# Gated cross-attention followed by a mixture-of-experts feed-forward over 16 batches

A Trainium2 kernel in raw Bass, and a series of changes to it. Each change is traced through the code, then its result is given.

The kernel runs in stages, among them `scores_stage`, `mix_stage` and `ffn_stage`, each of which takes its SBUF tensors from its own ExitStack, while `keep` holds what must outlive a stage. Within a stage the sync engine moves rows between DRAM and double or triple buffers, the tensor engine multiplies high and low parts into PSUM, and the scalar, vector and gpsimd engines make those parts and the norms. `ffn_stage` runs 72 routed tiles between early and late shared-expert tiles and adds the weighted expert rows to each output row in `combine`. The first and last steps of the loops over batches and tiles are peeled as Python integers, and the middle steps run under `Fori`. Within a stage, order between engines and transfers comes from counted semaphores: one per compute instruction and 16 per transfer.

## The inputs

The reference program's inputs, by name, type and shape:

~~~text
x: float32 [16, 256, 512]
ctx_2048: float32 [16, 256, 512]
g_xattn: float32 [1]
g_ffn: float32 [1]
L0_xattn_Wh: float32 [4, 128, 128]
L0_xattn_wg_w: float32 [512, 512]
L0_xattn_wo_w: float32 [512, 512]
L0_xattn_gn_gamma: float32 [512]
L0_xattn_gn_beta: float32 [512]
L0_ffn_gate_w: float32 [8, 512]
L0_ffn_expert_gate: float32 [8, 352, 512]
L0_ffn_expert_up: float32 [8, 352, 512]
L0_ffn_expert_down: float32 [8, 512, 352]
L0_ffn_shared_gate: float32 [704, 512]
L0_ffn_shared_up: float32 [704, 512]
L0_ffn_shared_down: float32 [512, 704]
~~~

## The kernel

This version passes the check below. Parts that the changes do not touch are left out, as marked.

~~~python
import numpy as np
import concourse.bass as bass
from concourse import mybir
from contextlib import ExitStack
F32, F32R, BF16, I32 = mybir.dt.float32, mybir.dt.float32r, mybir.dt.bfloat16, mybir.dt.int32
ALU = mybir.AluOpType
ACT = mybir.ActivationFunctionType
AX = mybir.AxisListType
P = 128
B, S, DIM = 16, 256, 512
H, HD = 4, 128
NT = B * S // P
KC = DIM // P
E, INT = 8, 352
NB = E + 2
IP = 384
IC = IP // P
NJ = 2 * B * S // P + E
EF = 2
NC = KC + IC
TA = 2 * (E - EF)
PAD = INT - (IC - 1) * P
LN_EPS, GN_EPS = 1e-5, 1e-3
def wait(e, sem, count):
    if isinstance(count, int) and count <= 0:
        return
    e.wait_ge(sem, count)
# ... lines 28 to 30 left out
def pairs(e, n, peel, step):
    for t in range(peel):
        step(t, t % 2)
    with e.Fori(0, (n - 2 * peel) // 2) as i:
        step(2 * i + peel, 0)
        step(2 * i + peel + 1, 1)
    for t in range(n - peel, n):
        step(t, t % 2)
def is_between(t, lo, hi):
    return not isinstance(t, int) or lo <= t < hi
EXW = 2 * (KC * 2 * INT + IC * DIM)
# ... lines 42 to 51 left out
def scores_stage(nc, io, keep):
    ctx = ExitStack()
    with ctx:
        def sb(name, shape, dt):
            return ctx.enter_context(nc.sbuf_tensor(name, shape, dt))
        def pb(name, shape):
            return ctx.enter_context(nc.psum_tensor(name, shape, F32))
        def sem(name):
            return ctx.enter_context(nc.semaphore(name))
# ... lines 61 to 64 left out
        xt_lo = sb("xt_lo", [P, 2, 2, KC, P], F32R)
        ct_in = sb("ct_in", [P, 2, H, S], F32)
        ct_hi = sb("ct_hi", [P, 2, H, S], F32R)
        ct_lo = sb("ct_lo", [P, 2, H, S], F32R)
        q_hi = sb("q_hi", [P, H, S], F32R)
        q_lo = sb("q_lo", [P, H, S], F32R)
        w_out = keep["w_out"]
        wg_hi = sb("wg_hi", [P, KC, DIM], F32R)
        wg_lo = sb("wg_lo", [P, KC, DIM], F32R)
        g_hi = sb("g_hi", [P, H, HD], F32R)
        g_lo = sb("g_lo", [P, H, HD], F32R)
        wht = sb("wht", [P, H, HD], F32)
        zeros = sb("zeros", [P, DIM], BF16)
        stats = sb("stats", [P, 2, 2, 6], F32)
        mv = sb("mv", [P, 2, 2, 2], F32)
        sd = sb("sd", [P, 2, 2], F32)
        rstd = sb("rstd", [P, 2, 2], F32)
        eps = sb("eps", [P, 1], F32)
        decay = sb("decay", [P, 3, DIM], F32)
        wg_in = sb("wg_in", [P, KC, DIM], F32)
        masked = wg_in
        stage = sb("stage", [P, 2, 2 * INT], F32)
        parts = sb("parts", [P, 2, 2, 2 * INT], BF16)
        s_ps = pb("s_ps", [P, 3, DIM])
        t_ps = pb("t_ps", [P, 2, DIM])
# ... lines 90 to 97 left out
        chain, var_ready, sd_ready, xn_ready = sem("chain"), sem("var_ready"), sem("sd_ready"), sem("xn_ready")
        xt_made, xt_high, xt_low = sem("xt_made"), sem("xt_high"), sem("xt_low")
        q_made, q_high, q_low = sem("q_made"), sem("q_high"), sem("q_low")
        ct_high, ct_low = sem("ct_high"), sem("ct_low")
        gate_made, gate_relu, s_added = sem("gate_made"), sem("gate_relu"), sem("s_added")
        a_ready, a_high, upper_set = sem("a_ready"), sem("a_high"), sem("upper_set")
        gates_loaded, wht_loaded, s_abs, a_split, mix_loaded, mix_high = sem("gates_loaded"), sem("wht_loaded"), sem("s_abs"), sem("a_split"), sem("mix_loaded"), sem("mix_high")
        stage_loaded = [sem("stage_loaded0"), sem("stage_loaded1")]
        parts_store = [sem("parts_store0"), sem("parts_store1")]
        pool_chain, tanh_done, passed = sem("pool_chain"), sem("tanh_done"), sem("passed")
        block = ctx.enter_context(nc.Block())
        def bank(t, i):
            return t[:, i, :]
# ... lines 111 to 115 left out
        def _(sp):
            sp.dma_start(wht[:, :, :], io["wht"]).then_inc(wht_loaded, 16)
            sp.dma_start(x_in[:, 0, :, :], io["x_batch"](0)).then_inc(x_loaded[0], 16)
            sp.dma_start(ident[:, :], io["ident"]).then_inc(consts_in, 16)
            sp.dma_start(wg_in[:, :, :], io["wg"]).then_inc(wg_loaded, 16)
            def step(b, k):
                if not (isinstance(b, int) and b == 0):
                    wait(sp, xn_ready, b - 1)
                    sp.dma_start(x_in[:, k, :, :], io["x_batch"](b)).then_inc(x_loaded[k], 16)
                wait(sp, ct_low, b - 1)
                sp.dma_start(ct_in[:, k, :, :], io["ct_batch"](b)).then_inc(ct_loaded[k], 16)
                if isinstance(b, int) and b == 0:
                    sp.dma_start(gates[:, 0:2], io["gates"]).then_inc(gates_loaded, 16)
                if isinstance(b, int) and b == 1:
                    sp.dma_start(decay[:, :, :], io["decay"]).then_inc(decay_loaded, 16)
                    sp.dma_start(keep["wh"][:, :, :], io["wh"]).then_inc(mix_loaded, 16)
                    for n in range(2):
                        sp.dma_start(keep["c_in"][:, n, :, :], io["c_batch"](n)).then_inc(mix_loaded, 16)
            pairs(sp, B, 2, step)
        @block.scalar
        def _(act):
            act.wait_ge(eps_set, 1)
            def root(b, k):
                act.wait_ge(var_ready, b + 1)
                act.activation(sd[:, k, :], mv[:, k, :, 1], ACT.Sqrt, bias=eps[:, 0:1]).then_inc(sd_ready, 1)
            def xt_high_part(b, k):
                for q in range(2):
                    act.wait_ge(xt_made, 2 * b + q + 1)
                    wait(act, gate_made, 2 * b - 2)
                    act.activation(xt_hi[:, k, q, :, :], bank(t_ps, q).rearrange("p (k t) -> p k t", k=KC),
                                   ACT.Copy).then_inc(xt_high, 1)
            def ct_high_part(b, k):
                act.wait_ge(ct_loaded[k], 16 * (b // 2) + 16 if isinstance(b, int) else (b - k) * 8 + 16)
                wait(act, s_added, b - 1)
                act.activation(ct_hi[:, k, :, :], ct_in[:, k, :, :], ACT.Copy).then_inc(ct_high, 1)
            def gate_out(b, q):
                act.wait_ge(gate_made, 2 * b + q + 1)
                wait(act, gate_store[q], 16 * b)
                act.activation(w_out[:, q, :], w_ps[:, :], ACT.Relu).then_inc(gate_relu, 1)
                act.wait_ge(gate_relu, 2 * b + q + 1)
                act.dma_start(io["gate_tile"](b, q), w_out[:, q, :]).then_inc(gate_store[q], 16)
            root(0, 0)
            act.wait_ge(g_made, 1)
# ... lines 159 to 164 left out
            def step(b, k):
                if isinstance(b, int) and b == B - 2:
                    act.wait_ge(mix_loaded, 48)
                    for n in ("wh", "c_in"):
                        high = keep[{"wh": "wh_hi", "c_in": "c_hi"}[n]]
                        flat = [t[:, :, :] if n == "wh" else t[:, :, :, :] for t in (high, keep[n])]
                        act.activation(flat[0], flat[1], ACT.Copy).then_inc(mix_high, 1)
                for i in range(2):
                    act.wait_ge(q_made, 2 * b + i + 1)
                    wait(act, s_added, b)
                    act.activation(q_hi[:, 2 * i:2 * i + 2, :], bank(q_ps, i).rearrange("p (h s) -> p h s", h=2),
                                   ACT.Copy).then_inc(q_high, 1)
                if is_between(b, 0, B - 1):
                    xt_high_part(b + 1, 1 - k)
                    ct_high_part(b + 1, 1 - k)
                if is_between(b, 0, B - 2):
                    root(b + 2, k)
                if isinstance(b, int) and b == B - 1:
                    gate_out(B - 2, 1)
                else:
                    gate_out(b, 0)
                if not isinstance(b, int) or b < B - 2:
                    gate_out(b, 1)
            pairs(act, B, 2, step)
            act.wait_ge(gates_loaded, 16)
            act.activation(gates[:, 2:4], gates[:, 0:2], ACT.Tanh).then_inc(tanh_done, 1)
            act.wait_ge(s_added, B)
            for i in range(3):
                act.activation(masked[:, i, :], bank(s_ps, i), ACT.Abs).then_inc(s_abs, 1)
            gate_out(B - 1, 0)
            for i in range(3):
                act.wait_ge(a_ready, i + 1)
                act.activation(a_part(at_hi, i), masked_part(i), ACT.Copy).then_inc(a_high, 1)
            gate_out(B - 1, 1)
        @block.vector
        def _(dve):
            links = [0]
            def link(ins):
                links[0] += 1
                ins.then_inc(chain, 1)
                dve.wait_ge(chain, links[0])
            dve.memset(eps[:, :], LN_EPS).then_inc(eps_set, 1)
            dve.memset(zeros[:, :], 0.0).then_inc(zero_set, 1)
            def moments(b, k, n):
# ... lines 209 to 225 left out
            def xt_low_part(b, k):
                for q in range(2):
                    dve.wait_ge(xt_high, 2 * b + q + 1)
                    dve.tensor_tensor(xt_lo[:, k, q, :, :], bank(t_ps, q).rearrange("p (k t) -> p k t", k=KC),
                                      xt_hi[:, k, q, :, :].bitcast(F32), ALU.subtract).then_inc(xt_low, 1)
            def ct_low_part(b, k):
                dve.wait_ge(ct_high, b + 1)
                dve.tensor_tensor(ct_lo[:, k, :, :], ct_in[:, k, :, :], ct_hi[:, k, :, :].bitcast(F32),
                                  ALU.subtract).then_inc(ct_low, 1)
            moments(0, 0, 0)
            normalise(0, 0, 0)
            dve.wait_ge(g_high, 1)
            dve.tensor_tensor(g_lo[:, :, :], bank(q_ps, 0).rearrange("p (h d) -> p h d", h=H),
                              g_hi[:, :, :].bitcast(F32), ALU.subtract).then_inc(g_split, 1)
            xt_low_part(0, 0)
            moments(1, 1, 2)
            normalise(1, 1, 2)
            dve.wait_ge(wg_high, 1)
            dve.tensor_tensor(wg_lo[:, :, :], wg_in[:, :, :], wg_hi[:, :, :].bitcast(F32),
                              ALU.subtract).then_inc(wg_split, 1)
            ct_low_part(0, 0)
            def step(b, k):
                if is_between(b, 0, B - 2):
                    moments(b + 2, k, 2 * b + 4)
                for i in range(2):
                    dve.wait_ge(q_high, 2 * b + i + 1)
                    dve.tensor_tensor(q_lo[:, 2 * i:2 * i + 2, :], bank(q_ps, i).rearrange("p (h s) -> p h s", h=2),
                                      q_hi[:, 2 * i:2 * i + 2, :].bitcast(F32), ALU.subtract).then_inc(q_low, 1)
                if is_between(b, 0, B - 1):
                    xt_low_part(b + 1, 1 - k)
                    ct_low_part(b + 1, 1 - k)
                if is_between(b, 0, B - 2):
                    normalise(b + 2, k, 2 * b + 4)
                if isinstance(b, int) and b == B - 2:
                    dve.wait_ge(mix_high, 2)
                    dve.tensor_tensor(keep["wh_lo"][:, :, :], keep["wh"][:, :, :], keep["wh_hi"][:, :, :].bitcast(F32),
                                      ALU.subtract)
                    for n in range(2):
                        dve.tensor_tensor(keep["c_lo"][:, n, :, :], keep["c_in"][:, n, :, :],
                                          keep["c_hi"][:, n, :, :].bitcast(F32), ALU.subtract)
# ... lines 266 to 268 left out
            for i in range(3):
                m = masked[:, i, :]
                dve.wait_ge(s_abs, i + 1)
                link(dve.tensor_tensor(m, m, decay[:, i, :], ALU.mult))
                dve.tensor_scalar(m, m, 1.0, None, ALU.max).then_inc(a_ready, 1)
            for i in range(3):
                dve.wait_ge(a_high, i + 1)
# ... lines 276 to 278 left out
        def _(pool):
            links = [0]
            def link(ins):
                links[0] += 1
                ins.then_inc(pool_chain, 1)
                pool.wait_ge(pool_chain, links[0])
            pool.memset(at_hi[:, :, 1, 0:P].bitcast(F32), 1.0).then_inc(upper_set, 1)
            pool.memset(at_lo[:, :, 1, 0:P].bitcast(F32), 0.0).then_inc(upper_set, 1)
            shared_weights(pool, io, keep, stage, parts, stage_loaded, parts_store, link)
# ... lines 288 to 313 left out
            def step(b, k):
                pe.wait_ge(xt_high, 2 * b + 2)
                pe.wait_ge(xt_low, 2 * b + 2)
                for i in range(2):
                    wait(pe, q_low, 2 * b + i - 1)
                    for h in (2 * i, 2 * i + 1):
                        out = q_ps[:, i, (h % 2) * S:(h % 2 + 1) * S]
                        for n, (g, a) in enumerate(((g_hi, xt_hi), (g_hi, xt_lo), (g_lo, xt_hi))):
                            mm = pe.matmul(out, g[:, h, :], a[:, k, :, h, :], start=(n == 0), stop=(n == 2))
                    mm.then_inc(q_made, 1)
                if is_between(b, 0, B - 1):
                    turn(b + 1, 1 - k)
                if isinstance(b, int) and b == 0:
                    pe.wait_ge(wg_split, 1)
                if isinstance(b, int) and b == B - 1:
                    gate(B - 2, 1 - k, 1)
                else:
                    gate(b, k, 0)
                pe.wait_ge(q_high, 2 * b + 2)
                pe.wait_ge(q_low, 2 * b + 2)
                pe.wait_ge(ct_high, b + 1)
                pe.wait_ge(ct_low, b + 1)
                for h in range(H):
                    for kt in range(2):
                        out = s_ps[:, h // 2, (h % 2) * S:(h % 2 + 1) * S] if kt == 0 else s_ps[:, 2, h * P:(h + 1) * P]
                        for c, a in ((ct_hi, q_hi), (ct_hi, q_lo), (ct_lo, q_hi)):
                            mm = pe.matmul(out, c[:, k, h, kt * P:(kt + 1) * P], a[:, h, kt * P:S], start=False,
                                           stop=False, skip_group_check=True)
                mm.then_inc(s_added, 1)
                if isinstance(b, int) and b == B - 1:
                    gate(b, k, 0)
                if not (isinstance(b, int) and b == B - 2):
                    gate(b, k, 1)
# ... lines 347 to 379 left out
def mix_stage(nc, io, keep):
    ctx = ExitStack()
    with ctx:
        def sb(name, shape, dt):
            return ctx.enter_context(nc.sbuf_tensor(name, shape, dt))
        def pb(name, shape):
            return ctx.enter_context(nc.psum_tensor(name, shape, F32))
        def sem(name):
            return ctx.enter_context(nc.semaphore(name))
# ... lines 389 to 459 left out
            def step(b, k):
                if is_between(b, 0, B - 1):
                    wait(sp, z_ready, 2 * b)
                    sp.dma_start(w_in[:, 1 - k, :, :], io["gate_batch"](b + 1)).then_inc(w_loaded[1 - k], 16)
                if is_between(b, 0, B):
                    wait(sp, x1_ready, 2 * b - 2)
                    sp.dma_start(x_in[:, k, :, :], io["x_batch"](b)).then_inc(x_loaded[k], 16)
                if is_between(b, 0, B - 2):
                    wait(sp, c_low, b - 1)
                    sp.dma_start(c_in[:, k, :, :], io["c_batch"](b + 2)).then_inc(c_loaded[k], 16)
                if isinstance(b, int) and b == B:
                    sp.wait_ge(xt_store[0], 16 * (B - 3))
                    sp.dma_start(keep["xt_parts"][:, 0, :, :], io["xt_row"](0)).then_inc(keep["xt_loaded"][0], 16)
                if is_between(b - 2, 0, B):
                    stores(b - 2, 1)
                    for q in range(2):
                        sp.wait_ge(xt_low, 2 * (b - 2) + q + 1)
                        sp.dma_start(io["xt_tile"](b - 2, q), xt16[:, q, :, :]).then_inc(xt_store[q], 16)
                if is_between(b - 1, 0, B):
                    stores(b - 1, 0)
            batches(sp, step)
        @block.scalar
        def _(act):
# ... lines 483 to 487 left out
            def u_high_part(b):
                for i in range(2):
                    act.wait_ge(u_made, 2 * b + i + 1)
                    wait(act, o_made, 2 * b)
                    act.activation(u_hi[:, 2 * i:2 * i + 2, :], u_ps[:, i, :].rearrange("p (h s) -> p h s", h=2),
                                   ACT.Copy).then_inc(u_high, 1)
            def norm_o(b, q):
                act.wait_ge(o_var, 2 * b + q + 1)
                act.activation(o_sd[:, q:q + 1], o_mv[:, q, 1:2], ACT.Sqrt, bias=eps[:, 1:2]).then_inc(o_root, 1)
                act.wait_ge(o_scale, 2 * b + q + 1)
                wait(act, z_ready, 2 * b + q - 1)
                act.activation(nrm[:, q, :], o_ps[:, q, :], ACT.Identity, bias=o_rstd[:, q, 1:2],
                               scale=o_rstd[:, q, 0:1]).then_inc(n_ready, 1)
            def norm_x(b, q):
                act.wait_ge(x_var, 2 * b + q + 1)
                act.activation(x_sd[:, q:q + 1], x_mv[:, q, 1:2], ACT.Sqrt, bias=eps[:, 0:1]).then_inc(x_root, 1)
                act.wait_ge(x_scale, 2 * b + q + 1)
                wait(act, xt_made, 2 * b + q - 1)
                wait(act, xn_store[q], 16 * b)
                act.activation(xn[:, q, :], x1[:, q, :], ACT.Identity, bias=x_rstd[:, q, 1:2],
                               scale=x_rstd[:, q, 0:1]).then_inc(xn_ready, 1)
            u_high_part(0)
            act.wait_ge(wo_in, 16)
            act.activation(wo_hi[:, :, :], wo[:, :, :], ACT.Copy).then_inc(weights_high, 1)
            def step(b, k):
                if is_between(b - 2, 0, B):
                    norm_x(b - 2, 1)
                if is_between(b, 0, B):
                    norm_o(b, 0)
                    norm_o(b, 1)
                if is_between(b - 1, 0, B):
                    for q in range(2):
                        act.wait_ge(zt_made, 2 * (b - 1) + q + 1)
                        wait(act, y_made, 2 * (b - 2) + q + 1)
                        act.activation(zt_hi[:, q, :, :], y_ps[:, q, :].rearrange("p (k t) -> p k t", k=KC),
                                       ACT.Copy).then_inc(zt_high, 1)
                if is_between(b, 0, B - 1):
                    u_high_part(b + 1)
                if is_between(b - 2, 0, B):
                    for q in range(2):
                        act.wait_ge(xt_made, 2 * (b - 2) + q + 1)
                        wait(act, xt_low, 2 * (b - 2) + q - 1)
                        act.activation(xt[:, q, :], t_ps[:, q, :], ACT.Copy).then_inc(xt_copied, 1)
                if is_between(b - 2, 0, B):
                    for q in range(2):
                        act.wait_ge(xt_copied, 2 * (b - 2) + q + 1)
                        wait(act, xt_store[q], 16 * (b - 2))
                        act.activation(xt16[:, q, 0, :], xt[:, q, :], ACT.Copy).then_inc(xt_high, 1)
                if is_between(b, 0, B - 2):
                    c_high_part(b + 2, k)
                if is_between(b - 1, 0, B):
                    norm_x(b - 1, 0)
            batches(act, step)
        @block.vector
        def _(dve):
            dve.memset(eps[:, 0:1], LN_EPS).then_inc(eps_set, 1)
            dve.memset(eps[:, 1:2], GN_EPS).then_inc(eps_set, 1)
            LINKS = 2
            def norm(src, stats, mv, sd, rstd, var, root, scale, n, i, q):
# ... lines 547 to 557 left out
            def residual(b, q, n):
                dve.wait_ge(y_made, 2 * b + q + 1)
                dve.wait_ge(x_loaded[kof(b, q)], xcount(b))
                wait(dve, x1_store[q], 16 * b)
                wait(dve, xn_ready, 2 * b + q - 1)
                dve.scalar_tensor_tensor(out=x1[:, q, :], in0=y_ps[:, q, :], scalar=gates[:, 2:3],
# ... lines 564 to 572 left out
            def u_low_part(b):
                for i in range(2):
                    dve.wait_ge(u_high, 2 * b + i + 1)
                    dve.tensor_tensor(u_lo[:, 2 * i:2 * i + 2, :], u_ps[:, i, :].rearrange("p (h s) -> p h s", h=2),
                                      u_hi[:, 2 * i:2 * i + 2, :].bitcast(F32), ALU.subtract).then_inc(u_low, 1)
            u_low_part(0)
            dve.wait_ge(weights_high, 1)
            dve.tensor_tensor(wo_lo[:, :, :], wo[:, :, :], wo_hi[:, :, :].bitcast(F32),
                              ALU.subtract).then_inc(weights_split, 1)
            def step(b, k):
                if is_between(b - 2, 0, B):
                    parity[0] = k
                    residual(b - 2, 1, LINKS * links_before(b, 0))
                if is_between(b, 0, B):
                    norm_o(b, 0, LINKS * links_before(b, 1))
                    norm_o(b, 1, LINKS * links_before(b, 2))
                if is_between(b - 3, 0, B):
                    keep_logits(b - 3)
                if is_between(b - 1, 0, B):
                    for q in range(2):
                        dve.wait_ge(zt_high, 2 * (b - 1) + q + 1)
                        dve.tensor_tensor(zt_lo[:, q, :, :], y_ps[:, q, :].rearrange("p (k t) -> p k t", k=KC),
                                          zt_hi[:, q, :, :].bitcast(F32), ALU.subtract).then_inc(zt_low, 1)
                if is_between(b, 0, B - 1):
                    u_low_part(b + 1)
                if is_between(b - 2, 0, B):
                    for q in range(2):
                        dve.wait_ge(xt_high, 2 * (b - 2) + q + 1)
                        dve.tensor_tensor(xt16[:, q, 1, :], xt[:, q, :], xt16[:, q, 0, :],
                                          ALU.subtract).then_inc(xt_low, 1)
                if is_between(b - 1, 0, B):
                    parity[0] = 1 - k
                    residual(b - 1, 0, LINKS * links_before(b, 3))
            def keep_logits(b):
                for q in range(2):
                    dve.wait_ge(r_made, 2 * b + q + 1)
                    dve.tensor_copy(logits_of(b, q), t_ps[:, q, 0:E]).then_inc(r_kept, 1)
            def logits_of(b, q):
                t = 2 * b + q
                return logits[:, t, :] if isinstance(t, int) else logits[:, bass.ds(t, 1), :].rearrange("p a e -> p (a e)")
            def links_before(b, part):
                if not isinstance(b, int):
                    return 4 * b - 3 + part
# ... lines 616 to 625 left out
        def _(pool):
            def c_low_part(b, k):
                pool.wait_ge(c_high, b - 1)
                pool.tensor_tensor(c_lo[:, k, :, :], c_in[:, k, :, :], c_hi[:, k, :, :].bitcast(F32),
                                   ALU.subtract).then_inc(c_low, 1)
            pool.wait_ge(consts_in, 96)
            def step(b, k):
                if is_between(b, 0, B):
                    for q in range(2):
                        i = 2 * b + q
                        pool.wait_ge(n_ready, i + 1)
                        pool.tensor_tensor(nrm[:, q, :], nrm[:, q, :], affine[:, 0, :], ALU.mult).then_inc(pool_chain, 1)
                        pool.wait_ge(pool_chain, 2 * i + 1)
                        pool.tensor_tensor(nrm[:, q, :], nrm[:, q, :], affine[:, 1, :], ALU.add).then_inc(pool_chain, 1)
                        pool.wait_ge(pool_chain, 2 * i + 2)
                        pool.wait_ge(w_loaded[k], (b - k) * 8 + 16)
                        wait(pool, zt_made, i - 3)
                        pool.tensor_tensor(z[:, k, q, :], nrm[:, q, :], w_in[:, k, q, :], ALU.mult).then_inc(z_ready, 1)
                if is_between(b, 0, B - 2):
                    c_low_part(b + 2, k)
            batches(pool, step)
# ... lines 647 to 710 left out
def ffn_stage(nc, io, keep):
    ctx = ExitStack()
    with ctx:
        def sb(name, shape, dt):
            return ctx.enter_context(nc.sbuf_tensor(name, shape, dt))
        def pb(name, shape):
            return ctx.enter_context(nc.psum_tensor(name, shape, F32))
        def sem(name):
            return ctx.enter_context(nc.semaphore(name))
# ... lines 720 to 774 left out
        row_ready = sem("row_ready")
        block = ctx.enter_context(nc.Block())
        UA = 2 * TA
        USES = [len(range(i, NC, 3)) for i in range(3)]
        def unit_of(t, late):
            return 2 * t + (NJ if late else 0)
        def shared_steps(e, late, step):
            first, n = (TA, NT - TA) if late else (0, TA)
            for t in range(first, first + 2):
                step(t, t % 2)
            with e.Fori(0, (n - 4) // 2) as i:
                step(2 * i + first + 2, 0)
                step(2 * i + first + 3, 1)
            for t in range(first + n - 2, first + n):
                step(t, t % 2)
        def late_pairs(e, pair):
            n = (NT - TA) // 2
            pair(0)
            pair(1)
            with e.Fori(0, n - 3) as i:
                pair(i + 2)
            pair(n - 1)
        CUTS = (((0, 1), (1, 2), (2, 3), (3, 4)), ((4, 5), (5, 7), (7, 7), (7, 7)))
        def inside(t, late, d):
            return not isinstance(t, int) or (TA if late else 0) <= t + d < (NT if late else TA)
        def chunk(y, c):
            x = y + EF
            n, width = chunk_shape(c)
            halves = [ex[0:n, x, part_start(p, c):part_start(p, c) + width] if isinstance(x, int) else
                      ex[0:n, bass.ds(x, 1), part_start(p, c):part_start(p, c) + width].rearrange("p a n -> p (a n)")
                      for p in range(2)]
            return rows[0:n, c % 3, 0:width], chunk_in_dram(io, x, c), *halves
        @block.sync
        def _(sp):
            def load_xt(t, k, late):
                if late and isinstance(t, int) and t < TA + 2:
                    sp.wait_ge(gu_made, UA + NJ - 1 + t - TA)
                else:
                    wait(sp, gu_made, unit_of(t, late) - 2)
                sp.dma_start(xt[:, k, :, :], io["xt_row"](t)).then_inc(xt_loaded[k], 16)
            def load_acc(t, k):
                wait(sp, acc_store[k], (t - k) * 8)
                sp.dma_start(acc[:, k, :], io["x1_row"](t)).then_inc(acc_loaded[k], 16)
            def store_acc(t, k):
                sp.wait_ge(acc_ready, t + 1)
                sp.dma_start(io["acc_row"](t), acc[:, k, :]).then_inc(acc_store[k], 16)
            def load_row(m, k):
                wait(sp, row_ready, m - 2)
                sp.dma_start(row_in[:, k, :], io["acc_row"](m)).then_inc(row_loaded[k], 16)
            def store_out(m, k):
                sp.wait_ge(row_ready, m + 1)
                sp.dma_start(io["out_row"](m), out_row[:, k, :]).then_inc(out_store[k], 16)
            def load_chunk(y, c):
                buf, dram, _, _ = chunk(y, c)
                wait(sp, chunk_low, NC * y + (c - 2 if c > 2 else 0))
                sp.dma_start(buf, dram).then_inc(chunk_loaded[c % 3], 16)
            for s in keep["x1_store"] + keep["xn_store"] + keep["xt_store"]:
                sp.wait_ge(s, 16 * B)
            for c in range(3):
                load_chunk(0, c)
            load_xt(1, 1, False)
            load_acc(0, 0)
            def early(t, k, y):
                load_chunk(y, 6 if k else 3)
                if inside(t, False, -1):
                    store_acc(t - 1, 1 - k)
# ... lines 841 to 859 left out
                    load_xt(TA + 1, 1, True)
                sp.wait_ge(y_ready, j + 1)
                sp.dma_start(io["y_rows"](j), y_out[:, k, :]).then_inc(y_store[k], 16)
            pairs(sp, NJ, 2, routed)
            def late(i):
                t = 2 * i + TA
                if inside(t, True, 1) and not (isinstance(i, int) and i == 0):
                    load_xt(t + 1, 1, True)
                if inside(t, True, -1):
                    for d in range(2):
                        store_out(3 * i - 3 + d, d)
                for d in range(2):
                    load_row(3 * i + d, d)
                if inside(t, True, -1):
                    store_acc(t - 1, 1)
                load_acc(t + 1, 1)
                if inside(t, True, 2):
                    load_xt(t + 2, 0, True)
                if inside(t, True, -1):
                    store_out(3 * i - 1, 2)
                load_row(3 * i + 2, 2)
                if inside(t, True, 2):
                    store_acc(t, 0)
                    load_acc(t + 2, 0)
            late_pairs(sp, late)
            for m in range(3 * (NT - TA) // 2 - 3, NT):
                store_out(m, m % 3)
            for k in range(3):
                sp.wait_ge(out_store[k], 16 * len(range(k, NT, 3)))
        @block.scalar
        def _(act):
            def exponentials():
# ... lines 892 to 895 left out
            def silu_of(u, k):
                act.wait_ge(gu_made, u + 1)
                wait(act, h_ready, u - 1)
                act.activation(silu[:, k, :], gu_ps[:, k, 0, 0:INT], ACT.Silu).then_inc(silu_ready, 1)
# ... lines 900 to 916 left out
            def shared(t, k, late, y=None):
                u = unit_of(t, late)
                last = not late and isinstance(t, int) and t == TA - 1
                def cut(place):
                    if y is not None:
                        chunks(y, *CUTS[k][place])
                silu_of(u + 1, 1)
                cut(0)
                ht_high_of(u, 0)
                if last:
                    xe_high_of(0, 0)
                cut(1)
                if inside(t, late, 1):
                    silu_of(u + 2, 0)
                cut(2)
                ht_high_of(u + 1, 1)
                if last:
                    xe_high_of(1, 1)
                if not late and isinstance(t, int) and t == 0:
                    exponentials()
                cut(3)
# ... lines 938 to 966 left out
        def _(dve):
            links = [0]
            def link(ins):
                links[0] += 1
                ins.then_inc(chain, 1)
                dve.wait_ge(chain, links[0])
# ... lines 973 to 1038 left out
            def h_of(u, k):
                dve.wait_ge(silu_ready, u + 1)
                wait(dve, ht_made, u - 1)
                dve.tensor_tensor(h[:, k, 0:INT], silu[:, k, :], gu_ps[:, k, 1, 0:INT], ALU.mult).then_inc(h_ready, 1)
            def ht_low_of(u, k):
                dve.wait_ge(ht_high, u + 1)
                dve.tensor_tensor(ht[:, k, 1, :], h_ps[:, 0:IP], ht[:, k, 0, :], ALU.subtract).then_inc(ht_low, 1)
            def acc_of(t, k, late):
                dve.wait_ge(down_made, unit_of(t, late) + 2)
# ... lines 1048 to 1050 left out
            def chunks(y, lo, hi):
                for c in range(lo, hi):
                    buf, _, high, low = chunk(y, c)
                    dve.wait_ge(chunk_high, NC * y + c + 1)
                    dve.tensor_tensor(low, buf, high, ALU.subtract).then_inc(chunk_low, 1)
            def xe_low_of(j, k):
                dve.wait_ge(xe_high, j + 1)
                dve.tensor_tensor(xt[:, k, 1, :], x_ps[:, :], xt[:, k, 0, :], ALU.subtract).then_inc(xe_low, 1)
            def shared(t, k, late, y=None):
                u = unit_of(t, late)
                last = not late and isinstance(t, int) and t == TA - 1
                def between(place):
                    if y is not None:
                        chunks(y, *CUTS[k][place])
                    if not late and isinstance(t, int) and (t, place) in routing:
                        routing[t, place]()
                h_of(u + 1, 1)
                between(0)
                ht_low_of(u, 0)
                if last:
                    xe_low_of(0, 0)
                between(1)
                if inside(t, late, -1):
                    acc_of(t - 1, 1 - k, late)
                if inside(t, late, 1):
                    h_of(u + 2, 0)
                between(2)
                ht_low_of(u + 1, 1)
                if last:
                    xe_low_of(1, 1)
                between(3)
            first_expert()
            h_of(0, 0)
            for t in range(4):
# ... lines 1085 to 1098 left out
            def column(m):
                return slice(m, m + 1) if isinstance(m, int) else bass.ds(m, 1)
            def combine(m, k, turn, row=None):
                dve.wait_ge(y_loaded[k], turn * 32 + 32)
                if row is None:
                    row = row_in[:, k, :]
                    dve.wait_ge(row_loaded[k], turn * 16 + 16)
                else:
                    dve.wait_ge(acc_ready, m + 1)
                dve.scalar_tensor_tensor(out=row, in0=y_in[:, k, 0, :], scalar=weight[:, 0, column(m)], in1=row,
                                         op0=ALU.mult, op1=ALU.add).then_inc(chain, 1)
                dve.wait_ge(chain, links[0] + m + 1)
                wait(dve, out_store[k], turn * 16)
                dve.scalar_tensor_tensor(out=out_row[:, k, :], in0=y_in[:, k, 1, :], scalar=weight[:, 1, column(m)],
                                         in1=row, op0=ALU.mult, op1=ALU.add).then_inc(row_ready, 1)
            def late(i):
                shared(2 * i + TA, 0, True)
                if not (isinstance(i, int) and i == 0):
                    combine(3 * i - 1, 2, i - 1)
                shared(2 * i + TA + 1, 1, True)
                combine(3 * i, 0, i)
                combine(3 * i + 1, 1, i)
            pairs(dve, NJ, 2, routed)
            h_of(unit_of(TA, True), 0)
            late_pairs(dve, late)
            done = 3 * (NT - TA) // 2 - 1
            combine(done, 2, done // 3)
            combine(NT - 2, (NT - 2) % 3, (NT - 2) // 3, acc[:, 0, :])
            acc_of(NT - 1, 1, True)
            combine(NT - 1, (NT - 1) % 3, (NT - 1) // 3, acc[:, 1, :])
        @block.gpsimd
        def _(pool):
            links = [0]
            def link(ins):
                links[0] += 1
                ins.then_inc(pool_zero, 1)
                pool.wait_ge(pool_zero, links[0])
            link(pool.memset(slot_token[:, :], 0))
            pool.dma_start(io["table"], slot_token[:, :]).then_inc(table_clear, 16)
            for s in keep["x1_store"] + keep["xn_store"] + keep["xt_store"]:
                pool.wait_ge(s, 16 * B)
            link(pool.memset(ex[PAD:P, :, EXW - 2 * DIM:EXW], 0.0))
            pool.wait_ge(table_clear, 16)
            pool.wait_ge(slots_ready, 1)
            def put(i, k):
                wait(pool, put_done[k], 64 * ((i - k) // 2) if isinstance(i, int) else (i - k) * 32)
                two_tiles = slice(2 * i, 2 * i + 2) if isinstance(i, int) else bass.ds(2 * i, 2)
# ... lines 1146 to 1148 left out
                for r in range(2):
                    for q in range(2):
                        pool.indirect_dma_start(io["table_cells"], bass.IndirectOffsetOnAxis(ap=put_at[:, k, r, q:q + 1], axis=0),
                                                put_token[:, k, q:q + 1], None).then_inc(put_done[k], 16)
            pairs(pool, NT // 2, 2, put)
            def fetch(j, k):
# ... lines 1155 to 1158 left out
                pool.indirect_dma_start(xg[:, k, :], None, io["xn_rows"],
                                        bass.IndirectOffsetOnAxis(ap=get_at[:, k, 0:1], axis=0)).then_inc(xg_loaded[k], 16)
            for k in range(2):
                pool.wait_ge(put_done[k], 64 * (NT // 4))
            pool.dma_start(slot_token[:, :], io["table"]).then_inc(table_loaded, 16)
            pool.wait_ge(table_loaded, 16)
            pairs(pool, NJ, 2, fetch)
            for s in y_store:
                pool.wait_ge(s, 8 * NJ)
            def collect(m, k):
                wait(pool, row_ready, m - 2)
                pool.tensor_copy(get_at[:, k, :], slot[:, :, m] if isinstance(m, int)
                                 else slot[:, :, bass.ds(m, 1)].rearrange("p r a -> p (r a)")).then_inc(staged, 1)
# ... lines 1172 to 1183 left out
        def _(pe):
            PARTS = ((0, 0), (0, 1), (1, 0))
# ... lines 1186 to 1217 left out
            def shared(t, k, late):
                u = unit_of(t, late)
                last = not late and isinstance(t, int) and t == TA - 1
                up(u + 1, 1, k, up_shared(1))
                turn_h(u, 0)
                if last:
                    turn_x(0, 0)
                if inside(t, late, -1):
                    down(u - 1, 1, 1 - k, down_shared(1), False, True)
                if inside(t, late, 1):
                    pe.wait_ge(xt_loaded[1 - k], (t + 1 - (1 - k)) * 8 + 16)
                    up(u + 2, 0, 1 - k, up_shared(0))
                turn_h(u + 1, 1)
                if last:
                    turn_x(1, 1)
                if not late and isinstance(t, int) and t == 0:
                    rank_in_tile()
                if late and isinstance(t, int) and t < TA + 2:
                    pe.wait_ge(y_ready, NJ)
                else:
                    wait(pe, acc_ready, t - 1)
                down(u, 0, k, down_shared(0), True, False)
# ... lines 1240 to 1288 left out
def build(nc, a, out):
    x_tiles = a["x"].rearrange("b (q p) c -> p b q c", p=P)
    scratch = {n: nc.dram_tensor(n, shape, dt).ap() for n, shape, dt in (
# ... lines 1292 to 1334 left out
    with ExitStack() as ctx:
        def sb(name, shape, dt):
            return ctx.enter_context(nc.sbuf_tensor(name, shape, dt))
        keep = {
            "ident": sb("ident", [P, P], F32), "gates": sb("gates", [P, 4], F32), "logits": sb("logits", [P, NT, E], F32),
            "shu_hi": sb("shu_hi", [P, 2, KC, 2 * INT], BF16), "shu_lo": sb("shu_lo", [P, 2, KC, 2 * INT], BF16),
            "shd_hi": sb("shd_hi", [P, 2, IC, DIM], BF16), "shd_lo": sb("shd_lo", [P, 2, IC, DIM], BF16),
            "xt_parts": sb("xt_parts", [P, 2, 2, DIM], BF16), "tri": sb("tri", [P, P], F32), "ones": sb("ones", [P, P], F32),
            "iota": sb("iota", [P, E + NJ], F32), "token": sb("token", [P, NT], I32),
            **{n: [ctx.enter_context(nc.semaphore(f"{n}{k}")) for k in range(2)]
               for n in ("gate_store", "x1_store", "xn_store", "xt_store", "xt_loaded")}}
        with ExitStack() as two:
            keep["w_out"] = two.enter_context(nc.sbuf_tensor("w_out", [P, 2, DIM], F32))
            for n, dt in (("c_in", F32), ("c_hi", F32R), ("c_lo", F32R)):
                keep[n] = two.enter_context(nc.sbuf_tensor(n, [P, 2, 2, DIM], dt))
            for n, dt in (("wh", F32), ("wh_hi", F32R), ("wh_lo", F32R)):
                keep[n] = two.enter_context(nc.sbuf_tensor(n, [P, H, HD], dt))
            for n in ("at_hi", "at_lo"):
                keep[n] = two.enter_context(nc.sbuf_tensor(n, [P, H, 2, S], F32R))
# ... lines 1354 to 1370 left out
def kernel(x, ctx_2048, g_xattn, g_ffn, L0_xattn_Wh, L0_xattn_wg_w, L0_xattn_wo_w, L0_xattn_gn_gamma,
# ... lines 1372 to 1393 left out
    aps = {n: nc.dram_tensor(n + "_dram", v.shape, mybir.dt.from_np(v.dtype), kind="ExternalInput").ap()
           for n, v in arrays.items()}
    out = nc.dram_tensor("out_dram", (B, S, DIM), F32, kind="ExternalOutput").ap()
# ... lines 1397 to 1400 left out
~~~

## The check

Each version is built for the chip and then run in the instruction-level simulator with its race detector on. The run must end, and the outputs must be finite and agree with the reference within bounds. A version can fail by a data race (a PSUM bank conflict among them), a semaphore race, a deadlock, NaN or inf, wrong values, a read of memory that it has not written, or a refusal by the build. The simulator fills memory that was never written with NaN and refuses most reads of bytes that still belong to an earlier tile.

## Change 1, to the kernel above

~~~diff
--- before.py
+++ after.py
@@ -68,7 +68,7 @@
         ct_lo = sb("ct_lo", [P, 2, H, S], F32R)
         q_hi = sb("q_hi", [P, H, S], F32R)
         q_lo = sb("q_lo", [P, H, S], F32R)
-        w_out = keep["w_out"]
+        w_out = sb("w_out", [P, 2, DIM], F32)
         wg_hi = sb("wg_hi", [P, KC, DIM], F32R)
         wg_lo = sb("wg_lo", [P, KC, DIM], F32R)
         g_hi = sb("g_hi", [P, H, HD], F32R)
@@ -828,10 +828,10 @@
                 buf, dram, _, _ = chunk(y, c)
                 wait(sp, chunk_low, NC * y + (c - 2 if c > 2 else 0))
                 sp.dma_start(buf, dram).then_inc(chunk_loaded[c % 3], 16)
+            for c in range(3):
+                load_chunk(0, c)
             for s in keep["x1_store"] + keep["xn_store"] + keep["xt_store"]:
                 sp.wait_ge(s, 16 * B)
-            for c in range(3):
-                load_chunk(0, c)
             load_xt(1, 1, False)
             load_acc(0, 0)
             def early(t, k, y):
@@ -1162,6 +1162,8 @@
                 pool.wait_ge(put_done[k], 64 * (NT // 4))
             pool.dma_start(slot_token[:, :], io["table"]).then_inc(table_loaded, 16)
             pool.wait_ge(table_loaded, 16)
+            for s in keep["xn_store"]:
+                pool.wait_ge(s, 16 * B)
             pairs(pool, NJ, 2, fetch)
             for s in y_store:
                 pool.wait_ge(s, 8 * NJ)
@@ -1344,7 +1346,6 @@
             **{n: [ctx.enter_context(nc.semaphore(f"{n}{k}")) for k in range(2)]
                for n in ("gate_store", "x1_store", "xn_store", "xt_store", "xt_loaded")}}
         with ExitStack() as two:
-            keep["w_out"] = two.enter_context(nc.sbuf_tensor("w_out", [P, 2, DIM], F32))
             for n, dt in (("c_in", F32), ("c_hi", F32R), ("c_lo", F32R)):
                 keep[n] = two.enter_context(nc.sbuf_tensor(n, [P, 2, 2, DIM], dt))
             for n, dt in (("wh", F32), ("wh_hi", F32R), ("wh_lo", F32R)):
~~~

This allocates `w_out` inside `scores_stage`, moves the first three `load_chunk` calls ahead of the sync engine's store waits, and adds a `gpsimd` wait on `xn_store` before `fetch`. Two things are to be checked: whether every `gate_store` transfer has finished reading `w_out` before its bytes are reused, and whether the bytes of `rows` are free of earlier stores when those chunks land.

`gate_out` stores `w_out[:, q, :]` once per batch, so `gate_store[q]` ends at 16 x 16 = 256. Its guard `wait(act, gate_store[q], 16 * b)` asks for 240 at batch 15, which covers fifteen stores. `gate_out(B - 1, 0)` and `gate_out(B - 1, 1)` close the scalar program, and no later refill waits for them.

`keep["w_out"]` sat on the `two` stack, which outlives `scores_stage`. On the stack of `scores_stage` its bytes are released with that stage, and a tensor of `mix_stage`, such as `wo`, can take them over. The load counted by `wo_in` feeds a copy ahead of batch 0 and needs no gate tile of batch 15. The Trainium skill's DMA page lets only a full completion count show that a transfer has ended, so `wo` may be written while the sixteenth store on `gate_store[0]` still reads `w_out`: a data race.

`load_chunk(0, c)` for c = 0 to 2 passes `wait` a count of 0, which returns at once, so those loads no longer wait for the stores, but the bytes of `rows` lie above all tensors of `mix_stage`, so none of its stores reads them. They also come a stage later than the reuse of `w_out`.

Verdict: it fails with a data race.

Result: the version failed with a data race.

~~~text
RaceCondition: Single-core race (core 0)
WRITE(wo) without proper synchronization with prior op READ(w_out) that updates gate_store0 to 256, but this WRITE only waited on gate_store0 >= 240. Both are SDMA packets (numbered per (queue, engine) ring, over the whole run, in the order their producers registered them): prior is packets on HWDGE queue of Activation (qActDynamicHW) engines 0,1,2,3,4,5,6,7,8,9,10,11,12,13,14,15 (#30 on engine 0); current is packets on HWDGE queue of SP (qSPDynamicHW) engines 0,1,2,3,4,5,6,7,8,9,10,11,12,13,14,15 (#40 on engine 0): different DMA queues, and nothing but a waited semaphore orders packets across [cut]
[cut]
~~~

## Change 2, to the kernel above

This one passes the check and is taken as given; a later change starts from it.

~~~diff
--- before.py
+++ after.py
@@ -576,9 +576,6 @@
                     dve.tensor_tensor(u_lo[:, 2 * i:2 * i + 2, :], u_ps[:, i, :].rearrange("p (h s) -> p h s", h=2),
                                       u_hi[:, 2 * i:2 * i + 2, :].bitcast(F32), ALU.subtract).then_inc(u_low, 1)
             u_low_part(0)
-            dve.wait_ge(weights_high, 1)
-            dve.tensor_tensor(wo_lo[:, :, :], wo[:, :, :], wo_hi[:, :, :].bitcast(F32),
-                              ALU.subtract).then_inc(weights_split, 1)
             def step(b, k):
                 if is_between(b - 2, 0, B):
                     parity[0] = k
@@ -600,6 +597,10 @@
                         dve.wait_ge(xt_high, 2 * (b - 2) + q + 1)
                         dve.tensor_tensor(xt16[:, q, 1, :], xt[:, q, :], xt16[:, q, 0, :],
                                           ALU.subtract).then_inc(xt_low, 1)
+                if isinstance(b, int) and b == 0:
+                    dve.wait_ge(weights_high, 1)
+                    dve.tensor_tensor(wo_lo[:, :, :], wo[:, :, :], wo_hi[:, :, :].bitcast(F32),
+                                      ALU.subtract).then_inc(weights_split, 1)
                 if is_between(b - 1, 0, B):
                     parity[0] = 1 - k
                     residual(b - 1, 0, LINKS * links_before(b, 3))
~~~

## Change 3, on top of change 2

This one passes the check and is taken as given; a later change starts from it.

~~~diff
--- before.py
+++ after.py
@@ -245,7 +245,8 @@
                               ALU.subtract).then_inc(wg_split, 1)
             ct_low_part(0, 0)
             def step(b, k):
-                if is_between(b, 0, B - 2):
+                late = isinstance(b, int) and b == 0
+                if is_between(b, 0, B - 2) and not late:
                     moments(b + 2, k, 2 * b + 4)
                 for i in range(2):
                     dve.wait_ge(q_high, 2 * b + i + 1)
@@ -254,6 +255,8 @@
                 if is_between(b, 0, B - 1):
                     xt_low_part(b + 1, 1 - k)
                     ct_low_part(b + 1, 1 - k)
+                if late:
+                    moments(b + 2, k, 2 * b + 4)
                 if is_between(b, 0, B - 2):
                     normalise(b + 2, k, 2 * b + 4)
                 if isinstance(b, int) and b == B - 2:
@@ -507,8 +510,6 @@
                 act.activation(xn[:, q, :], x1[:, q, :], ACT.Identity, bias=x_rstd[:, q, 1:2],
                                scale=x_rstd[:, q, 0:1]).then_inc(xn_ready, 1)
             u_high_part(0)
-            act.wait_ge(wo_in, 16)
-            act.activation(wo_hi[:, :, :], wo[:, :, :], ACT.Copy).then_inc(weights_high, 1)
             def step(b, k):
                 if is_between(b - 2, 0, B):
                     norm_x(b - 2, 1)
@@ -533,6 +534,9 @@
                         act.wait_ge(xt_copied, 2 * (b - 2) + q + 1)
                         wait(act, xt_store[q], 16 * (b - 2))
                         act.activation(xt16[:, q, 0, :], xt[:, q, :], ACT.Copy).then_inc(xt_high, 1)
+                if isinstance(b, int) and b == 0:
+                    act.wait_ge(wo_in, 16)
+                    act.activation(wo_hi[:, :, :], wo[:, :, :], ACT.Copy).then_inc(weights_high, 1)
                 if is_between(b, 0, B - 2):
                     c_high_part(b + 2, k)
                 if is_between(b - 1, 0, B):
@@ -790,11 +794,16 @@
                 step(t, t % 2)
         def late_pairs(e, pair):
             n = (NT - TA) // 2
-            pair(0)
-            pair(1)
-            with e.Fori(0, n - 3) as i:
-                pair(i + 2)
+            for i in range(3):
+                pair(i)
+            with e.Fori(0, n - 4) as i:
+                pair(i + 3)
             pair(n - 1)
+        def combined(i):
+            if isinstance(i, int) and i < 3:
+                even, odd = (([], [0, 1]), ([2], [3, 4]), ([5, 6], [7, 8]))[i]
+                return [[(m, m % 3, m // 3) for m in part] for part in (even, odd)]
+            return [(3 * i, 0, i)], [(3 * i + 1, 1, i), (3 * i + 2, 2, i)]
         CUTS = (((0, 1), (1, 2), (2, 3), (3, 4)), ((4, 5), (5, 7), (7, 7), (7, 7)))
         def inside(t, late, d):
             return not isinstance(t, int) or (TA if late else 0) <= t + d < (NT if late else TA)
@@ -864,26 +873,27 @@
             pairs(sp, NJ, 2, routed)
             def late(i):
                 t = 2 * i + TA
-                if inside(t, True, 1) and not (isinstance(i, int) and i == 0):
+                even, odd = combined(i)
+                if inside(t, True, -1):
                     load_xt(t + 1, 1, True)
-                if inside(t, True, -1):
-                    for d in range(2):
-                        store_out(3 * i - 3 + d, d)
-                for d in range(2):
-                    load_row(3 * i + d, d)
+                    for m, k, _ in combined(i - 1)[1]:
+                        store_out(m, k)
+                load_row(*odd[0][:2])
                 if inside(t, True, -1):
                     store_acc(t - 1, 1)
                 load_acc(t + 1, 1)
+                load_row(*odd[1][:2])
                 if inside(t, True, 2):
                     load_xt(t + 2, 0, True)
-                if inside(t, True, -1):
-                    store_out(3 * i - 1, 2)
-                load_row(3 * i + 2, 2)
+                for m, k, _ in even:
+                    store_out(m, k)
                 if inside(t, True, 2):
                     store_acc(t, 0)
                     load_acc(t + 2, 0)
+                    for m, k, _ in combined(i + 1)[0]:
+                        load_row(m, k)
             late_pairs(sp, late)
-            for m in range(3 * (NT - TA) // 2 - 3, NT):
+            for m in range(3 * (NT - TA) // 2 - 2, NT):
                 store_out(m, m % 3)
             for k in range(3):
                 sp.wait_ge(out_store[k], 16 * len(range(k, NT, 3)))
@@ -1057,7 +1067,7 @@
             def xe_low_of(j, k):
                 dve.wait_ge(xe_high, j + 1)
                 dve.tensor_tensor(xt[:, k, 1, :], x_ps[:, :], xt[:, k, 0, :], ALU.subtract).then_inc(xe_low, 1)
-            def shared(t, k, late, y=None):
+            def shared(t, k, late, y=None, row=None):
                 u = unit_of(t, late)
                 last = not late and isinstance(t, int) and t == TA - 1
                 def between(place):
@@ -1076,6 +1086,8 @@
                 if inside(t, late, 1):
                     h_of(u + 2, 0)
                 between(2)
+                if row is not None:
+                    combine(*row)
                 ht_low_of(u + 1, 1)
                 if last:
                     xe_low_of(1, 1)
~~~

## Change 4, on top of change 3

~~~diff
--- before.py
+++ after.py
@@ -80,6 +80,7 @@
         sd = sb("sd", [P, 2, 2], F32)
         rstd = sb("rstd", [P, 2, 2], F32)
         eps = sb("eps", [P, 1], F32)
+        warm = sb("warm", [P, 1], F32)
         decay = sb("decay", [P, 3, DIM], F32)
         wg_in = sb("wg_in", [P, KC, DIM], F32)
         masked = wg_in
@@ -101,7 +102,8 @@
         ct_high, ct_low = sem("ct_high"), sem("ct_low")
         gate_made, gate_relu, s_added = sem("gate_made"), sem("gate_relu"), sem("s_added")
         a_ready, a_high, upper_set = sem("a_ready"), sem("a_high"), sem("upper_set")
-        gates_loaded, wht_loaded, s_abs, a_split, mix_loaded, mix_high = sem("gates_loaded"), sem("wht_loaded"), sem("s_abs"), sem("a_split"), sem("mix_loaded"), sem("mix_high")
+        gates_loaded, wht_loaded, warmed, s_abs = sem("gates_loaded"), sem("wht_loaded"), sem("warmed"), sem("s_abs")
+        a_split, mix_loaded, mix_high = sem("a_split"), sem("mix_loaded"), sem("mix_high")
         stage_loaded = [sem("stage_loaded0"), sem("stage_loaded1")]
         parts_store = [sem("parts_store0"), sem("parts_store1")]
         pool_chain, tanh_done, passed = sem("pool_chain"), sem("tanh_done"), sem("passed")
@@ -135,6 +137,7 @@
         @block.scalar
         def _(act):
             act.wait_ge(eps_set, 1)
+            act.activation(warm[:, :], eps[:, :], ACT.Sqrt).then_inc(warmed, 1)
             def root(b, k):
                 act.wait_ge(var_ready, b + 1)
                 act.activation(sd[:, k, :], mv[:, k, :, 1], ACT.Sqrt, bias=eps[:, 0:1]).then_inc(sd_ready, 1)
@@ -783,6 +786,8 @@
         USES = [len(range(i, NC, 3)) for i in range(3)]
         def unit_of(t, late):
             return 2 * t + (NJ if late else 0)
+        def buffers_of(late):
+            return (NJ % 2, 1 - NJ % 2) if late else (0, 1)
         def shared_steps(e, late, step):
             first, n = (TA, NT - TA) if late else (0, TA)
             for t in range(first, first + 2):
@@ -818,7 +823,7 @@
         def _(sp):
             def load_xt(t, k, late):
                 if late and isinstance(t, int) and t < TA + 2:
-                    sp.wait_ge(gu_made, UA + NJ - 1 + t - TA)
+                    sp.wait_ge(gu_made, UA + NJ - (NJ - 1 - k) % 2)
                 else:
                     wait(sp, gu_made, unit_of(t, late) - 2)
                 sp.dma_start(xt[:, k, :, :], io["xt_row"](t)).then_inc(xt_loaded[k], 16)
@@ -1125,17 +1130,13 @@
                 dve.scalar_tensor_tensor(out=out_row[:, k, :], in0=y_in[:, k, 1, :], scalar=weight[:, 1, column(m)],
                                          in1=row, op0=ALU.mult, op1=ALU.add).then_inc(row_ready, 1)
             def late(i):
-                shared(2 * i + TA, 0, True)
-                if not (isinstance(i, int) and i == 0):
-                    combine(3 * i - 1, 2, i - 1)
-                shared(2 * i + TA + 1, 1, True)
-                combine(3 * i, 0, i)
-                combine(3 * i + 1, 1, i)
+                for k, rows_now in enumerate(combined(i)):
+                    shared(2 * i + TA + k, k, True, row=rows_now[0] if len(rows_now) == 2 else None)
+                    for row in rows_now[-1:]:
+                        combine(*row)
             pairs(dve, NJ, 2, routed)
             h_of(unit_of(TA, True), 0)
             late_pairs(dve, late)
-            done = 3 * (NT - TA) // 2 - 1
-            combine(done, 2, done // 3)
             combine(NT - 2, (NT - 2) % 3, (NT - 2) // 3, acc[:, 0, :])
             acc_of(NT - 1, 1, True)
             combine(NT - 1, (NT - 1) % 3, (NT - 1) // 3, acc[:, 1, :])
~~~

This adds an early `Sqrt` into `warm`, rewrites the `gu_made` threshold in `load_xt`, adds `buffers_of`, and makes the vector `late` follow `combined`. Two things are to be checked: whether each `combine` runs once, in row order, with its `load_row` and `store_out` partners able to progress, and whether the new threshold covers the last routed reads of each `xt` buffer.

`combined` yields 0, 1 at pair 0; 2 then 3, 4; 5, 6 then 7, 8; then 3i and 3i+1, 3i+2 up to 29. A two-row part hands its first row to `shared` and its second to the `combine` after it. Rows 0 to 29 run once in order, as `links[0] + m + 1` demands, and 30 and 31 follow.

With t = 2i + TA and i of at least 3, sync stores 3i-2 and 3i-1, whose combines ended the previous pair. It then loads 3i+1 and 3i+2 on `row_ready` 3i-1 and 3i, already reached. `store_out` of 3i needs tile t, row 3i and `load_xt(t + 1, 1, True)`, all issued earlier. Combine 3i+1 follows `acc_of(t, ...)` and the next tile's `h_of`; `load_acc(t, 0)` and `load_xt(t + 2, 0, True)` precede that store. In pairs 1 and 2, `load_row` of 6 and 8 wait for combines 3 and 5, and rows 3 and 5 and the `load_xt` of tiles 16 and 17 that those combines need are issued before. Every `out_store` wait concerns row m-3, issued before.

`NJ` is 72 and `UA` is 24. Routed tiles alternate buffers, so tile 70 is the last on buffer 0 and 71 on buffer 1. The threshold is 96 - 71 % 2 = 95 for k = 0 and 96 - 70 % 2 = 96 for k = 1, exactly past those reads.

Verdict: it passes the check.

Result: the version passed the check.

## Change 5, to the kernel above

~~~diff
--- before.py
+++ after.py
@@ -125,7 +125,7 @@
                 wait(sp, ct_low, b - 1)
                 sp.dma_start(ct_in[:, k, :, :], io["ct_batch"](b)).then_inc(ct_loaded[k], 16)
                 if isinstance(b, int) and b == 0:
-                    sp.dma_start(gates[:, 0:2], io["gates"]).then_inc(gates_loaded, 16)
+                    sp.dma_start(gates[:, 0:2], io["gates"]).then_inc(consts_in, 16)
                 if isinstance(b, int) and b == 1:
                     sp.dma_start(decay[:, :, :], io["decay"]).then_inc(decay_loaded, 16)
                     sp.dma_start(keep["wh"][:, :, :], io["wh"]).then_inc(mix_loaded, 16)
@@ -186,7 +186,7 @@
                 if not isinstance(b, int) or b < B - 2:
                     gate_out(b, 1)
             pairs(act, B, 2, step)
-            act.wait_ge(gates_loaded, 16)
+            act.wait_ge(consts_in, 32)
             act.activation(gates[:, 2:4], gates[:, 0:2], ACT.Tanh).then_inc(tanh_done, 1)
             act.wait_ge(s_added, B)
             for i in range(3):
~~~

This makes the load of `gates[:, 0:2]` increment `consts_in` instead of `gates_loaded`, and makes the scalar engine wait for 32 on `consts_in` before the `Tanh`. Two things are to be checked: whether a wait for 16 on `consts_in` elsewhere in `scores_stage` still implies that `ident` has fully landed, and whether 32 on `consts_in` implies that `gates` has fully landed.

The sync engine issues the `ident` load with 16 on `consts_in`, then the `wg_in` load. At step 0, `wait(sp, ct_low, b - 1)` gets a count of -1 and returns at once, so the `ct_in` load and then the `gates` load follow with no wait between. The `gates` load now also adds 16 to `consts_in`, and both transfers can be in flight together.

Each covers 128 partitions. The Trainium skill's DMA page says such a transfer runs on 16 engines, each adding one as its own share lands. Fifteen arrivals from `ident` and one from `gates` already make 16. A wait for 16 meant `ident` alone while `ident` was the sole contributor; now it can pass with part of `ident` still missing. That is a semaphore race, and the same page reports stale reads on the chip from two transfers sharing one semaphore.

The two loads contribute 16 each, so `act.wait_ge(consts_in, 32)` needs all 32 arrivals, and `gates` has landed before the `Tanh`. That place holds, but the wait for 16 no longer names one transfer.

Verdict: it fails with a semaphore race.

Result: the version failed with a semaphore race.

~~~text
SemaphoreRace: PE (I-784) waits for semaphore $110 consts_in >= 16, which can be met by SP (I-54) (incremented it to 16) and also by SP (I-57) (incremented it to 32): on hardware the wait may pass after either.
~~~
